# A change to a kernel

A Trainium2 kernel in raw Bass. Each change is traced through the code before it is run; then its result is given, and at the end why.

## The inputs

From the reference program:

~~~python
kernel_name = 'mk_conv_attn_hybrid_d2_conv_nchw768_r4_f5f95c'
~~~

The reference program's inputs, by name, type and shape:

~~~text
x: float32 [8, 192, 16, 16]
L0_conv_conv_w: float32 [192, 220]
L0_conv_conv_b: float32 [192]
L1_attn_wq: float32 [192, 192]
L1_attn_wk: float32 [192, 192]
L1_attn_wv: float32 [192, 192]
L1_ffn_Wg: float32 [8, 192]
L1_ffn_bg: float32 [8]
L1_ffn_W1: float32 [8, 469, 192]
L1_ffn_W2: float32 [8, 469, 192]
L1_ffn_W3: float32 [8, 192, 469]
~~~

## The kernel

This version passes the check below. Parts that the changes do not touch are left out, as marked.

~~~python
from contextlib import ExitStack
import concourse.bass as bass
from concourse import mybir
F32 = mybir.dt.float32
F32R = mybir.dt.float32r
BF16 = mybir.dt.bfloat16
I32 = mybir.dt.int32
U32 = mybir.dt.uint32
ALU = mybir.AluOpType
ACT = mybir.ActivationFunctionType
AX_X = mybir.AxisListType.X
P = 128
IMAGES = 8
SIDE = 16
PIX = SIDE * SIDE
C = 192
CA, CB = P, C - P
HALVES = PIX // P
TILES = IMAGES * HALVES
GROUPS = 32
KERNEL = 7
REACH = KERNEL // 2
NEAR = P + 4 * SIDE
EDGE = REACH * SIDE + REACH
REACHED = 2 * EDGE + 1
TAPS = REACHED + 1
GROW = NEAR + EDGE
SHEAR = GROW + 1
HALF_SPAN = P * SHEAR
IMAGE_SPAN = HALVES * HALF_SPAN
SKEW = P - (PIX - NEAR) - EDGE
LAG = 4
QUARTER = TILES // 4
GANGS = ((0, 1), (1, 4), (4, 8))
PADDED = EDGE + PIX + EDGE
EXPERTS = 8
F = 469
FE = F + 1
FT = 4
W12 = 2 * FE
W3C = FT * C
STAGE = 2 * W12 + W3C
WALL = 3 * W12 + 2 * W3C
SLOTS = TILES + EXPERTS - 1
PAD = P
REGION = TILES * P + PAD
EMPTY = EXPERTS * REGION
NO_TOKEN = 1 << 20
ROW = C + 4
EPS_NORM = 1e-12
EPS = 1e-5
NEG = -1e30
SM_SCALE = float(C) ** -0.5
AHEAD = 2
# ... lines 55 to 66 left out
def build(nc, x_cm, x_tm, small1, small2, w_all, out):
    xs = nc.dram_tensor("token_rows", (EMPTY + P, ROW), F32).ap()
    near = nc.dram_tensor("near_rows", (IMAGES * IMAGE_SPAN + HALF_SPAN,), F32).ap()
    norms = nc.dram_tensor("pixel_norms", (IMAGES * PADDED,), F32).ap()
    top = ExitStack()
    with top:
        def sb(name, shape, dt=F32, ctx=top):
            return ctx.enter_context(nc.sbuf_tensor(name, shape, dt))
        def sem(name):
            return top.enter_context(nc.semaphore(name))
        bank = [top.enter_context(nc.psum_tensor(f"bank{i}", [P, 512], F32)) for i in range(8)]
        rows = sb("rows", [P, SLOTS, ROW])
        s2 = sb("small2_sb", [P, S2N])
        stage = sb("stage", [P, 2, STAGE])
        mH = sb("mH", [P, 4 * CA], F32R)
        mL = sb("mL", [P, 2 * CA], F32R)
        vwH = sb("vwH", [P, 2 * C], F32R)
        vwL = sb("vwL", [P, C], F32R)
        tri_sb = sb("tri_sb", [P, 2 * P], BF16)
        eps_c = sb("eps_c", [P, 1])
        run = sb("run", [P, EXPERTS])
        posi = sb("posi", [P, TILES], I32)
        def c2(name):
            return s2[:, S2[name][0]:S2[name][1]]
        ident = c2("id")
        early = ExitStack()
        early.enter_context(nc.sbuf_tensor("early_gap", [P, WALL], F32R))
        xcm = sb("xcm", [P, IMAGES, 2, PIX], ctx=early)
        s1 = sb("small1_sb", [P, S1N], ctx=early)
        f32t = sb("f32t", [P, 2, 2, PIX], ctx=early)
# ... lines 97 to 115 left out
        rn = sb("rn", [P, TILES], ctx=early)
        root = sb("root", [P, TILES], ctx=early)
        emptyt = sb("emptyt", [P, ROW], ctx=early)
        early.close()
        middle = ExitStack()
        middle.enter_context(nc.sbuf_tensor("middle_gap", [P, (EXPERTS - 1) * WALL], F32R))
        xn = sb("xn", [P, HALVES, 2 * CA], ctx=middle)
        XH = sb("XH", [P, 2, 2, PIX], F32R, middle)
        XL = sb("XL", [P, 2, 2, PIX], F32R, middle)
        UH = sb("UH", [P, 2, 2, PIX], F32R, middle)
        uAl = sb("uAl", [P, 2, PIX], F32R, middle)
        V = sb("V", [P, 2, HALVES, C], ctx=middle)
        sc_sb = sb("scores_sb", [P, 3 * P], ctx=middle)
        Pr = sb("probs", [P, 3 * P], ctx=middle)
        PT = sb("probs_t", [P, 3 * P], ctx=middle)
        xn2 = sb("xn2", [P, HALVES, C], ctx=middle)
        x2T = sb("x2T", [P, 2, PIX], ctx=middle)
        tstat = sb("tstat", [P, TILES, 6], ctx=middle)
        ln1 = sb("ln1", [P, TILES, 2], ctx=middle)
        ln2 = sb("ln2", [P, HALVES, 2], ctx=middle)
        lnv = sb("lnv", [P, HALVES], ctx=middle)
        rs0 = sb("rs0", [P, HALVES], ctx=middle)
        newt = sb("newt", [P, 2, TILES], ctx=middle)
        logs = sb("logs", [P, TILES], ctx=middle)
        guess = sb("guess", [P, TILES], ctx=middle)
        rsum = sb("rsum", [P, 2], ctx=middle)
        nmx = sb("nmx", [P, 2], ctx=middle)
        ssum = sb("ssum", [P, 2], ctx=middle)
        lg = sb("lg", [P, 2, EXPERTS], ctx=middle)
        gmx = sb("gmx", [P, 2], ctx=middle)
        oh = sb("oh", [P, 2, EXPERTS], BF16, middle)
        pos = sb("pos", [P, 2], ctx=middle)
        middle.close()
        wall = sb("wall", [P, EXPERTS, WALL], F32R)
        xf = sb("xf", [P, 2 * CA])
        FH = sb("FH", [P, 2, 2, P], F32R)
        FL = sb("FL", [P, 2, 2, P], F32R)
        gh = sb("gh", [P, 2, FT * P])
        HH = sb("HH", [P, 2, FT, P], F32R)
        HL = sb("HL", [P, 2, FT, P], F32R)
# ... lines 156 to 163 left out
        slot_row = sb("slot_row", [P, SLOTS], I32)
        def on(t, k):
            return not isinstance(t, int) or 0 <= t - k < IMAGES
        def c1(name):
            return s1[:, S1[name][0]:S1[name][1]]
# ... lines 169 to 177 left out
        prep_ready, m_ready, m_split, wsplit_hi, small_split = sem("prep_ready"), sem("m_ready"), sem("m_split"), sem("wsplit_hi"), sem("small_split")
# ... lines 179 to 201 left out
        def _(sp):
            def load_images(g):
                a, z = GANGS[g]
                sp.dma_start(xcm[:, a:z].rearrange("p b t x -> p b (t x)"), x_cm[a:z].rearrange("b p x -> p b x")).then_inc(cm_in[g], 16)
# ... lines 206 to 211 left out
            sp.dma_start(s1[:, conv0:attn0], small1[:, conv0:attn0]).then_inc(small1_in, 16)
            sp.dma_start(rows[:, 0:TILES, 0:C], x_tm).then_inc(tm_in, 16)
            sp.dma_start(s1[:, attn0:S1N], small1[:, attn0:S1N]).then_inc(attn_in, 16)
            sp.wait_ge(empty_ready, 1)
# ... lines 216 to 220 left out
            def weights_in(e):
                sp.dma_start(stage[:, e % 2], w_all[e]).then_inc(stage_in[e % 2], 16)
            def norms_to(b):
                sp.wait_ge(rn_ready, b + 1)
                at = PADDED * b + EDGE
                sp.dma_start(norms[at:at + PIX].rearrange("(h p) -> p h", p=P), rn[:, HALVES * b:HALVES * (b + 1)], allow_slow_non_contiguous=True).then_inc(norms_out[b % 2], 16)
            def norms_from(b):
                sp.wait_ge(norms_out[b % 2], 16 * (b // 2 + 1))
                sp.wait_ge(pads_out, 32)
                if b >= 2:
                    sp.wait_ge(masked, b - 1)
                window = bass.AP(tensor=norms.tensor, offset=PADDED * b, ap=[[1, REACHED], [1, PIX]])
                sp.dma_start(rnh[0:REACHED, b % 2], window).then_inc(rnh_in[b % 2], 16)
            def gram_to(b):
                sp.wait_ge(gram_taken, b + 1)
                at = IMAGE_SPAN * b
                to = near[at:at + IMAGE_SPAN].rearrange("(h x) -> h x", h=HALVES)[:, 0:P * GROW].rearrange("h (p c) -> p h c", c=GROW)
                sp.dma_start(to, gram[:, b % 2]).then_inc(near_out[b % 2], 16)
            def taps_from(b):
                if b >= 2:
                    sp.wait_ge(taps_t_ready, b - 1)
                sp.wait_ge(near_out[b % 2], 16 * (b // 2 + 1))
                at = IMAGE_SPAN * b
                of = near[at:at + HALVES * (HALF_SPAN + SKEW)].rearrange("(h x) -> h x", h=HALVES)[:, 0:HALF_SPAN].rearrange("h (p c) -> p h c", c=SHEAR)
                sp.dma_start(taps[:, b % 2, :, 0:REACHED], of[:, :, 0:REACHED]).then_inc(taps_in[b % 2], 16)
# ... lines 246 to 255 left out
            for e in range(2, EXPERTS):
                sp.wait_ge(wall_lo, e - 1)
                sp.wait_ge(wall_q, e - 1)
                weights_in(e)
            sp.wait_ge(scattered, 16 * TILES)
            sp.wait_ge(empty_out, 16 * (EXPERTS + 1))
            sp.wait_ge(table_ready, 1)
            def load_slot(j, par, k):
                if k is not None:
                    sp.wait_ge(slot_in[par], 16 * k)
                sp.wait_ge(table_ready, 1)
                off = sp.value_load(slot_row[0:1, bass.ds(j, 1)], min_val=0, max_val=EMPTY)
                sp.dma_start(rows[:, bass.ds(j, 1), :].rearrange("p a c -> p (a c)"), xs[bass.ds(off, P), :]).then_inc(slot_in[par], 16)
            for j in range(2):
                load_slot(j, j, None)
            with sp.Fori(1, SLOTS // 2) as i:
                for par in range(2):
                    load_slot(2 * i + par, par, i)
            load_slot(SLOTS - 1, (SLOTS - 1) % 2, (SLOTS - 1) // 2)
            for par in range(2):
                sp.wait_ge(out_sent[par], 16 * ((SLOTS + 1 - par) // 2))
        @block.gpsimd
        def _(pool):
            nc.gpsimd.memset(root[:], -0.5).then_inc(filled, 1)
            nc.gpsimd.memset(emptyt[:], 0.0).then_inc(filled, 1)
            nc.gpsimd.memset(gram[:].rearrange("p b h c -> p (b h c)"), 0.0).then_inc(filled, 1)
            nc.gpsimd.memset(taps[:].rearrange("p b h c -> p (b h c)"), 1.0).then_inc(filled, 1)
            nc.gpsimd.memset(rnm[:].rearrange("p b x -> p (b x)"), 1.0).then_inc(filled, 1)
            pool.wait_ge(filled, 2)
            nc.gpsimd.iota(emptyt[:, C + 2:C + 3].bitcast(I32), pattern=[[0, 1]], base=NO_TOKEN, channel_multiplier=0).then_inc(empty_ready, 1)
            nc.gpsimd.iota(rows[:, 0:TILES, C + 2].bitcast(I32), pattern=[[P, TILES]], base=0, channel_multiplier=1).then_inc(filled, 1)
            nc.gpsimd.memset(rows[:, 0:TILES, C + 3], 0.0).then_inc(filled, 1)
            def group_root(g):
                a, z = GANGS[g]
                pool.wait_ge(gvar_ready, g + 1)
                r = grs[:, a:z].rearrange("p b t -> p (b t)")
                nc.gpsimd.tensor_tensor(r, gvar[:, a:z].rearrange("p b t -> p (b t)"), root[:, 2 * a:2 * z], ALU.pow).then_inc(gstd_ready, 1)
                pool.wait_ge(gstd_ready, g + 1)
                nc.gpsimd.tensor_tensor(gnb[:, a:z], mv[:, a:z, :, 0], grs[:, a:z], ALU.mult).then_inc(gnorm_ready, 1)
            def pixel_root(b):
                at = slice(HALVES * b, HALVES * (b + 1))
                pool.wait_ge(ssq_ready, b + 1)
                nc.gpsimd.tensor_scalar(ssq[:, at], ssq[:, at], EPS_NORM * EPS_NORM, None, ALU.max).then_inc(ssq_kept, 1)
                pool.wait_ge(ssq_kept, b + 1)
                nc.gpsimd.tensor_tensor(rn[:, at], ssq[:, at], root[:, at], ALU.pow).then_inc(rn_ready, 1)
            def mask_norms(b):
                pool.wait_ge(rnh_in[b % 2], 16 * (b // 2 + 1))
                pool.wait_ge(small1_in, 16)
                if b >= 2:
                    pool.wait_ge(taps_copied, b - 1)
                nc.gpsimd.tensor_tensor(rnm[0:REACHED, b % 2], rnh[0:REACHED, b % 2], c1("beside")[0:REACHED], ALU.mult).then_inc(masked, 1)
            group_root(0)
            group_root(1)
            for i in range(1, IMAGES + 3):
                if i == 3:
                    group_root(2)
                if i <= IMAGES:
                    pixel_root(i - 1)
                if i >= 3:
                    mask_norms(i - 3)
            pool.wait_ge(conv_taken, IMAGES)
            pool.wait_ge(empty_out, 16 * (EXPERTS + 1))
            def scatter_tokens(b):
                pool.wait_ge(pos_ready, b + 1 + AHEAD)
                for h in range(HALVES):
                    j = 2 * b + h
                    pool.indirect_dma_start(out=xs, out_offset=bass.IndirectOffsetOnAxis(ap=posi[:, j:j + 1].bitcast(U32), axis=0),
                                            in_=rows[:, j], in_offset=None,
                                            bounds_check=EMPTY - 1, oob_is_err=False).then_inc(scattered, 16)
            def weights_lo(e, par):
                pool.wait_ge(wall_hi, e + 1)
                pool.wait_ge(tm_in, 16)
                w = wall[:, e]
                nc.gpsimd.tensor_tensor(w[:, W12:2 * W12], stage[:, par, 0:W12], w[:, 0:W12].bitcast(F32), ALU.subtract)
                w3 = w[:, 3 * W12:WALL].rearrange("p (k s c) -> p k s c", s=2, c=C)
                nc.gpsimd.tensor_tensor(w3[:, :, 1], stage[:, par, 2 * W12:STAGE].rearrange("p (k c) -> p k c", c=C),
                                        w3[:, :, 0].bitcast(F32), ALU.subtract).then_inc(wall_lo, 1)
            for t in range(1, IMAGES + 3):
                if t >= 3:
                    pool.wait_ge(pos_ready, t - 2 + AHEAD)
                if t < EXPERTS:
                    weights_lo(t - 1, 1 - t % 2)
                if t >= 3:
                    scatter_tokens(t - 3)
            weights_lo(EXPERTS - 1, (EXPERTS - 1) % 2)
            pool.sem_inc(yo_free, AHEAD)
            def send_slot(j, par):
                if j:
                    pool.wait_ge(out_sent[1 - par], 16 * ((j + 1) // 2))
                    pool.sem_inc(yo_free, 1)
                pool.wait_ge(y_taken, j + 1 + AHEAD)
                pool.wait_ge(tm_in, 16)
                pool.indirect_dma_start(out=out, out_offset=bass.IndirectOffsetOnAxis(ap=rows[:, j, C + 2:C + 3].bitcast(U32), axis=0),
                                        in_=yo[:, par], in_offset=None, bounds_check=TILES * P - 1, oob_is_err=False).then_inc(out_sent[par], 16)
            for j in range(SLOTS):
                send_slot(j, j % 2)
        @block.scalar
        def _(sc):
            sc.preload_act_table_set("natural_log_exp_and_others")
            def norm_pixels(b):
                if b >= 2:
                    sc.wait_ge(fl_ready, b - 1)
                for t in range(2):
                    ins = nc.scalar.activation(f32t[:, b % 2, t], xcm[:, b, t], ACT.Identity, scale=grs[:, b, t:t + 1], bias=gnb[:, b, t:t + 1])
                ins.then_inc(f_ready, 1)
            def high_pixels(b):
                sc.wait_ge(f_ready, b + 1)
                if b > LAG:
                    sc.wait_ge(conv_ready, b - LAG)
                nc.scalar.activation(f2[:, b % (LAG + 1), :, 0], f32t[:, b % 2], ACT.Copy).then_inc(fh_ready, 1)
            def take_gram(b):
                sc.wait_ge(gram_ready, b + 1)
                sc.wait_ge(rn_ready, b + 1)
                sc.wait_ge(filled, 3)
                if b >= 2:
                    sc.wait_ge(near_out[b % 2], 16 * (b // 2))
                for h in range(HALVES):
                    j, c0 = HALVES * b + h, EDGE * (1 - h)
                    ins = nc.scalar.activation(gram[:, b % 2, h, c0:c0 + NEAR], bank[4 + b % 2][:, NEAR * h:NEAR * (h + 1)], ACT.Copy, scale=rn[:, j:j + 1])
                ins.then_inc(gram_taken, 1)
            for i in range(IMAGES + 2):
# ... lines 377 to 384 left out
                    sc.wait_ge(small1_in, 16)
                    nc.scalar.activation(cfH[:], c1("cf"), ACT.Copy).then_inc(wsplit_hi, 1)
                    sc.wait_ge(wtap_ready, 1)
                    nc.scalar.activation(wtap[:], bank[1][0:TAPS, 0:C], ACT.Copy).then_inc(wtap_copied, 1)
            sc.wait_ge(m_ready, 1)
            nc.scalar.activation(mH[:], bank[2][:], ACT.Copy).then_inc(m_split, 1)
            sc.wait_ge(attn_in, 16)
            nc.scalar.activation(vwH[:], c1("wv"), ACT.Copy).then_inc(m_split, 1)
            sc.wait_ge(empty_out, 16 * (EXPERTS + 1))
            for s in (xn_ready, rs_ready, xh_ready, exp_ready, x2_copied, uh_ready, pt_copied, v_copied):
                sc.sem_inc(s, AHEAD)
            def weights_hi(part, e, par, loaded):
                if part == 0:
                    sc.wait_ge(conv_taken, IMAGES)
                    sc.wait_ge(stage_in[par], 16 * loaded)
                    sc.sem_inc(held, 1)
                w = wall[:, bass.ds(e, 1), :].rearrange("p a c -> p (a c)")
                if part == 0:
                    nc.scalar.activation(w[:, 0:W12], stage[:, par, 0:W12], ACT.Copy)
                elif part == 1:
                    nc.scalar.activation(w[:, 2 * W12:3 * W12], stage[:, par, W12:2 * W12], ACT.Copy)
                else:
                    w3 = w[:, 3 * W12:WALL].rearrange("p (k s c) -> p k s c", s=2, c=C)
                    nc.scalar.activation(w3[:, :, 0], stage[:, par, 2 * W12:STAGE].rearrange("p (k c) -> p k c", c=C), ACT.Copy).then_inc(wall_hi, 1)
            def step(t, par, loaded):
                if isinstance(t, int) and t == 1:
                    sc.wait_ge(ln1_ready, 2)
                if on(t, 0):
                    sc.wait_ge(xt_ready, t + 1 + AHEAD)
                    nc.scalar.activation(XH[:, par].rearrange("p t x -> p (t x)"), bank[0][:], ACT.Copy).then_inc(xh_ready, 1)
                if on(t, 1):
                    sc.wait_ge(max_ready, t + AHEAD)
                    nc.scalar.activation(Pr[:, 0:P], sc_sb[:, 0:P], ACT.Exp, scale=-1.0, bias=nmx[:, 0:1], accum_out=ssum[:, 0:1])
                    nc.scalar.activation(Pr[:, P:3 * P], sc_sb[:, P:3 * P], ACT.Exp, scale=-1.0, bias=nmx[:, 1:2],
                                         accum_out=ssum[:, 1:2]).then_inc(exp_ready, 1)
                if on(t, 0):
                    sc.wait_ge(u_ready, t + 1 + AHEAD)
                    nc.scalar.activation(UH[:, par].rearrange("p t x -> p (t x)"), bank[1][:], ACT.Copy).then_inc(uh_ready, 1)
                if on(t, 2):
                    sc.wait_ge(var_ready, t - 1 + AHEAD)
                    sc.wait_ge(rs_ready, t - 2 + AHEAD)
                    nc.scalar.activation(lnv[:], ln2[:, :, 1], ACT.Ln, bias=eps_c[:, 0:1]).then_inc(ln_ready, 1)
                    sc.wait_ge(ln_ready, t - 1)
                    nc.scalar.activation(rs0[:], lnv[:], ACT.Exp, scale=-0.5).then_inc(rs_ready, 1)
                if on(t, 1):
                    sc.wait_ge(pt_ready, t + AHEAD)
                    nc.scalar.activation(PT[:], bank[4][:, 0:3 * P], ACT.Copy).then_inc(pt_copied, 1)
                if on(t, -1):
                    norm_image(t)
                if on(t, 0):
                    sc.wait_ge(v_ready, t + 1 + AHEAD)
                    nc.scalar.activation(V[:, par].rearrange("p h c -> p (h c)"), bank[2][:, 0:HALVES * C], ACT.Copy).then_inc(v_copied, 1)
                if loaded is not None:
                    weights_hi(0, t - 1, 1 - par, loaded)
                if loaded is not None:
                    weights_hi(1, t - 1, 1 - par, loaded)
                if on(t, 2):
                    sc.wait_ge(t2t_ready, t - 1 + AHEAD)
                    nc.scalar.activation(x2T[:].rearrange("p t x -> p (t x)"), bank[6][:], ACT.Copy).then_inc(x2_copied, 1)
                if loaded is not None:
                    weights_hi(2, t - 1, 1 - par, loaded)
            def norm_image(t):
                sc.wait_ge(xt_ready, t + 1 + AHEAD)
                sc.sem_inc(held, 1)
                for h in range(HALVES):
                    j = 2 * t + (2 + h)
                    src = rows[:, bass.ds(j, 1), 0:C].rearrange("p a c -> p (a c)")
                    nb, rs = (ln1[:, bass.ds(j, 1), k:k + 1].rearrange("p a k -> p (a k)") for k in range(2))
                    nc.scalar.activation(xn[:, h, 0:C], src, ACT.Identity, scale=rs, bias=nb)
                    ins = nc.scalar.activation(xn[:, h, C:2 * CA], src[:, CA:C], ACT.Identity, scale=rs, bias=nb)
                ins.then_inc(xn_ready, 1)
            def guess_factors(lo, hi, n):
                sc.wait_ge(ln1_var, n)
                nc.scalar.activation(logs[:, lo:hi], ln1[:, lo:hi, 1], ACT.Ln, bias=eps_c[:, 0:1]).then_inc(ln1_log, 1)
                sc.wait_ge(ln1_log, n)
                nc.scalar.activation(guess[:, lo:hi], logs[:, lo:hi], ACT.Exp, scale=-0.5).then_inc(ln1_guess, 1)
            guess_factors(0, QUARTER, 1)
            sc.wait_ge(ln1_ready, 1)
# ... lines 463 to 470 left out
            for t in range(IMAGES - 1, IMAGES + 3):
                step(t, t % 2, (t - 1) // 2 + 1 if t < IMAGES else None)
            sc.wait_ge(pos_ready, IMAGES + AHEAD)
            for part in range(3):
                weights_hi(part, EXPERTS - 1, (EXPERTS - 1) % 2, EXPERTS // 2)
# ... lines 476 to 478 left out
            def ffn_step(j, par, back, mid, nxt):
                if back:
                    sc.wait_ge(gt_ready, j + AHEAD)
                    nc.scalar.activation(HH[:, 1 - par].rearrange("p k x -> p (k x)"), bank[5][:], ACT.Copy).then_inc(hh_ready, 1)
                if mid:
                    sc.wait_ge(h1_ready, j + 1 + AHEAD)
                    nc.scalar.activation(gh[:, par, 0:FE], bank[1 + 2 * par][:, 0:FE], ACT.Silu).then_inc(silu_ready, 1)
                if nxt:
                    sc.wait_ge(fxt_ready, j + 2 + AHEAD)
                    nc.scalar.activation(FH[:, 1 - par].rearrange("p t x -> p (t x)"), bank[0][:, 0:2 * P], ACT.Copy).then_inc(fh2_ready, 1)
# ... lines 489 to 497 left out
        def _(ve):
            steps = [0]
            def link(ins):
                steps[0] += 1
                ins.then_inc(dve, 1)
                ve.wait_ge(dve, steps[0])
            nc.vector.memset(eps_c[:], EPS).then_inc(prep_ready, 1)
            def low_parts(hi, lo, raw, width):
                nc.vector.tensor_tensor(lo[:], raw[:, 0:width], hi[:, 0:width].bitcast(F32), ALU.subtract)
                return nc.vector.tensor_tensor(hi[CB:P, width:2 * width], raw[CB:P, width:2 * width],
                                               hi[CB:P, width:2 * width].bitcast(F32), ALU.subtract)
            def image_stats(g, a, z):
                ve.wait_ge(cm_in[g], 16)
                for b in range(a, z):
                    for t in range(2):
                        ins = nc.vector.bn_stats(gst[:, b, t], xcm[:, b, t])
                return ins
            def moments(g):
                a, z = GANGS[g]
                st = gst[:, a:z].rearrange("p b t (e k) -> p (b t) e k", k=3)
                m = mq[:, a:z].rearrange("p b t e k -> p (b t) e k")
                s = msq[:, a:z].rearrange("p b t e -> p (b t) e")
                nc.vector.tensor_scalar(m[:, :, :, 0], st[:, :, :, 1], -1.0, None, ALU.mult)
                link(nc.vector.tensor_tensor(s, st[:, :, :, 1], st[:, :, :, 1], ALU.mult))
                nc.vector.scalar_tensor_tensor(out=m[:, :, :, 1], in0=st[:, :, :, 2], scalar=2.0 / PIX, in1=s,
                                               op0=ALU.mult, op1=ALU.add).then_inc(gstat_in, 1)
            def group_factors(g):
                a, z = GANGS[g]
                n = z - a
                ve.wait_ge(gstat_ready, g + 1)
                for t in range(2):
                    c0 = 8 * a + 4 * n * t
                    ins = nc.vector.tensor_reduce(mv[:, a:z, t], bank[0][:, c0:c0 + 4 * n].rearrange("p (b e k) -> p b k e", e=2, k=2), AX_X, ALU.add)
                link(ins)
                link(nc.vector.tensor_tensor(gvar[:, a:z], mv[:, a:z, :, 0], mv[:, a:z, :, 0], ALU.mult))
                nc.vector.scalar_tensor_tensor(out=gvar[:, a:z], in0=mv[:, a:z, :, 1], scalar=EPS, in1=gvar[:, a:z],
                                               op0=ALU.add, op1=ALU.subtract).then_inc(gvar_ready, 1)
            def split_pixels(b):
                par = b % (LAG + 1)
                ve.wait_ge(fh_ready, b + 1)
                if b >= 2:
                    ve.wait_ge(gram_ready, b - 1)
                nc.vector.tensor_tensor(f2[:, par, :, 1], f32t[:, b % 2], f2[:, par, :, 0].bitcast(F32), ALU.subtract).then_inc(fl_ready, 1)
                nc.vector.tensor_copy(fQ[0:CB, b % 2], f2[0:CB, par, 1, 0].bitcast(F32))
                ve.wait_ge(fl_ready, b + 1)
                nc.vector.tensor_copy(fQ[CB:P, b % 2], f2[CB:P, par, 1, 1].bitcast(F32)).then_inc(fq_ready, 1)
            def pixel_squares(b):
                ve.wait_ge(gram_ready, b + 1)
                ve.wait_ge(small2_in, 16)
                for h in range(HALVES):
                    c0 = NEAR * h + (NEAR - P) * h
                    ins = nc.vector.tensor_tensor_reduce(out=diag[:, b % LAG, h], in0=bank[4 + b % 2][:, c0:c0 + P], in1=ident, scale=1.0, scalar=0.0,
                                                         op0=ALU.mult, op1=ALU.add, accum_out=ssq[:, HALVES * b + h:HALVES * b + h + 1])
                ins.then_inc(ssq_ready, 1)
            def scale_taps(b):
                ve.wait_ge(taps_t_ready, b + 1)
                ve.wait_ge(masked, b + 1)
                if b >= 2:
                    ve.wait_ge(conv_ready, b - 1)
                nc.vector.tensor_tensor(tapsT[:, b % 2], bank[3][0:TAPS, 0:PIX], rnm[0:TAPS, b % 2], ALU.mult).then_inc(taps_copied, 1)
            def take_conv(b):
                ve.wait_ge(conv_ready, b + 1)
                ve.wait_ge(tm_in, 16)
                dst = rows[:, HALVES * b:HALVES * (b + 1), 0:C]
                nc.vector.tensor_tensor(dst, bank[6 + b % 2][:, 0:HALVES * C].rearrange("p (h c) -> p h c", c=C), dst, ALU.add).then_inc(conv_taken, 1)
            link(image_stats(0, *GANGS[0]))
            moments(0)
# ... lines 565 to 581 left out
                    ve.wait_ge(wsplit_hi, 1)
                    low_parts(cfH, cfL, c1("cf"), C).then_inc(small_split, 1)
                if i == 2:
                    group_factors(2)
                if i == IMAGES + 1:
                    ve.wait_ge(m_split, 2)
                    low_parts(mH, mL, bank[2], 2 * CA)
                    low_parts(vwH, vwL, c1("wv"), C).then_inc(attn_split, 1)
            ve.wait_ge(empty_out, 16 * (EXPERTS + 1))
            for s in (var_ready, o_taken, xn2_ready, xl_ready, max_ready, ul_ready, oh_ready, t2_ready, pos_ready):
                ve.sem_inc(s, AHEAD)
            ve.wait_ge(small2_in, 16)
            nc.vector.tensor_copy(tri_sb[:], c2("tri"))
            nc.vector.tensor_copy(run[:], c2("base"))
            LINKS = 18
            def hold():
                ve.sem_inc(held, 1)
            def newton(link, x, y, to, t):
                link(nc.vector.tensor_tensor(t, y, y, ALU.mult))
                link(nc.vector.scalar_tensor_tensor(out=t, in0=t, scalar=-0.5, in1=x, op0=ALU.mult, op1=ALU.mult))
                return nc.vector.scalar_tensor_tensor(out=to, in0=t, scalar=1.5, in1=y, op0=ALU.add, op1=ALU.mult)
            def token_stats(lo, hi):
                for j in range(lo, hi):
                    ins = nc.vector.bn_stats(tstat[:, j], rows[:, j, 0:C])
                link(ins)
                for j in range(lo, hi):
                    ins = nc.vector.bn_aggr(ln1[:, j], tstat[:, j])
                ins.then_inc(ln1_var, 1)
            def token_factors(lo, hi, n):
                x, t, y = newt[:, 0, lo:hi], newt[:, 1, lo:hi], ln1[:, lo:hi, 1]
                ve.wait_ge(ln1_var, n)
                link(nc.vector.tensor_scalar(x, y, EPS, None, ALU.add))
                ve.wait_ge(ln1_guess, n)
                link(newton(link, x, guess[:, lo:hi], y, t))
                nc.vector.scalar_tensor_tensor(out=ln1[:, lo:hi, 0], in0=ln1[:, lo:hi, 0], scalar=-1.0, in1=y,
                                               op0=ALU.mult, op1=ALU.mult).then_inc(ln1_ready, 1)
            ve.wait_ge(conv_taken, IMAGES)
            token_stats(0, QUARTER)
            token_factors(0, QUARTER, 1)
            def step(t, par, weights=True):
                done = [0]
                def link(ins):
                    done[0] += 1
                    ins.then_inc(dve2, 1)
                    ve.wait_ge(dve2, LINKS * t + done[0])
                wide = [P, HALVES, EXPERTS]
                if on(t, 2):
                    ve.wait_ge(o_ready, t - 1 + AHEAD)
                    link(nc.vector.reciprocal(rsum[:], ssum[:]))
                if on(t, 0):
                    ve.wait_ge(xh_ready, t + 1 + AHEAD)
                    nc.vector.tensor_tensor(XL[:, par].rearrange("p t x -> p (t x)"), bank[0][:],
                                            XH[:, par].rearrange("p t x -> p (t x)").bitcast(F32), ALU.subtract).then_inc(xl_ready, 1)
                if isinstance(t, int) and t == 0:
                    token_stats(QUARTER, TILES)
                if on(t, 1):
                    ve.wait_ge(s_ready, t + AHEAD)
                    hold()
                    nc.vector.tensor_tensor_reduce(out=sc_sb[:, 0:P], in0=bank[3][:, 0:P], in1=c2("mask")[:, 0:P], scale=-SM_SCALE, scalar=-NEG,
                                                   op0=ALU.add, op1=ALU.min, accum_out=nmx[:, 0:1])
                    nc.vector.tensor_tensor_reduce(out=sc_sb[:, P:3 * P], in0=bank[3][:, P:3 * P], in1=c2("mask")[:, P:3 * P], scale=-SM_SCALE,
                                                   scalar=-NEG, op0=ALU.add, op1=ALU.min, accum_out=nmx[:, 1:2]).then_inc(max_ready, 1)
                if on(t, 2):
                    for h in range(HALVES):
                        row = rows[:, bass.ds(2 * t + (h - 4), 1), 0:C].rearrange("p a c -> p (a c)")
                        ins = nc.vector.scalar_tensor_tensor(out=row, in0=bank[5][:, C * h:C * (h + 1)], scalar=rsum[:, h:h + 1], in1=row,
                                                             op0=ALU.mult, op1=ALU.add)
                    ins.then_inc(o_taken, 1)
                    ve.wait_ge(o_taken, t - 1 + AHEAD)
                    hold()
                    for h in range(HALVES):
                        ins = nc.vector.bn_stats(tstat[:, h], rows[:, bass.ds(2 * t + (h - 4), 1), 0:C].rearrange("p a c -> p (a c)"))
                    link(ins)
                    hold()
                    for h in range(HALVES):
                        ins = nc.vector.bn_aggr(ln2[:, h], tstat[:, h])
                    ins.then_inc(var_ready, 1)
                if on(t, 0):
                    ve.wait_ge(uh_ready, t + 1 + AHEAD)
                    nc.vector.tensor_tensor(uAl[:, par], bank[1][:, 0:PIX], UH[:, par, 0].bitcast(F32), ALU.subtract)
                    nc.vector.tensor_tensor(UH[CB:P, par, 1], bank[1][CB:P, PIX:2 * PIX], UH[CB:P, par, 1].bitcast(F32), ALU.subtract).then_inc(ul_ready, 1)
                if on(t, 2):
                    ve.wait_ge(var_ready, t - 1 + AHEAD)
                    link(nc.vector.tensor_scalar(newt[:, 0, 0:2], ln2[:, :, 1], EPS, None, ALU.add))
                    ve.wait_ge(rs_ready, t - 1 + AHEAD)
                    link(newton(link, newt[:, 0, 0:2], rs0[:], ln2[:, :, 1], newt[:, 1, 0:2]))
                    hold()
                    nc.vector.tensor_copy(rows[:, bass.ds(2 * t - 4, 2), C:C + 2], ln2[:]).then_inc(t2_ready, 1)
                    ve.wait_ge(t2t_ready, t - 2 + AHEAD)
                    for h in range(HALVES):
                        row = rows[:, bass.ds(2 * t + (h - 4), 1), 0:C].rearrange("p a c -> p (a c)")
                        ins = nc.vector.tensor_scalar(xn2[:, h], row, ln2[:, h, 0:1], ln2[:, h, 1:2], ALU.subtract, ALU.mult)
                    ins.then_inc(xn2_ready, 1)
                if on(t, 3):
                    ve.wait_ge(g_ready, t - 2 + AHEAD)
                    desc = c2("desc").rearrange("p (h e) -> p h e", h=2)
                    link(nc.vector.tensor_tensor(lg[:], bank[7][:, 0:2 * EXPERTS].rearrange("p (h e) -> p h e", h=2),
                                                 c2("bg").rearrange("p (h e) -> p h e", h=2), ALU.add))
                    link(nc.vector.tensor_reduce(gmx[:], lg[:], AX_X, ALU.max))
                    link(nc.vector.tensor_tensor(lg[:], lg[:], gmx[:].rearrange("p (h a) -> p h a", a=1).to_broadcast(wide), ALU.is_ge))
                    link(nc.vector.tensor_tensor(lg[:], lg[:], desc, ALU.mult))
                    link(nc.vector.tensor_reduce(gmx[:], lg[:], AX_X, ALU.max))
                    nc.vector.tensor_tensor(oh[:], lg[:], gmx[:].rearrange("p (h a) -> p h a", a=1).to_broadcast(wide), ALU.is_equal).then_inc(oh_ready, 1)
                if weights:
                    ve.wait_ge(wall_hi, t - 1)
                    w = wall[CB:P, bass.ds(t - 2, 1), 2 * W12:3 * W12].rearrange("p a c -> p (a c)")
                    nc.vector.tensor_tensor(w, stage[CB:P, par, W12:2 * W12], w.bitcast(F32), ALU.subtract).then_inc(wall_q, 1)
                if on(t, 3):
                    ve.wait_ge(pf_ready, t - 2 + AHEAD)
                    r1 = run[:].rearrange("p (h e) -> p h e", h=1).to_broadcast(wide)
                    link(nc.vector.tensor_tensor(lg[:], bank[7][:, 2 * EXPERTS:4 * EXPERTS].rearrange("p (h e) -> p h e", h=2), r1, ALU.add))
                    link(nc.vector.tensor_tensor(lg[:], lg[:], oh[:], ALU.mult))
                    nc.vector.tensor_tensor(run[:], run[:], bank[7][:, 4 * EXPERTS:5 * EXPERTS], ALU.add)
                    link(nc.vector.tensor_reduce(pos[:], lg[:], AX_X, ALU.add))
                    hold()
                    nc.vector.tensor_copy(posi[:, bass.ds(2 * t - 6, 2)], pos[:]).then_inc(pos_ready, 1)
                if done[0] < LINKS:
                    ve.sem_inc(dve2, LINKS - done[0])
                assert done[0] <= LINKS
            for t in range(3):
                step(t, t % 2, t > 1)
                if t == 0:
                    token_factors(QUARTER, TILES, 2)
            with ve.Fori(1, IMAGES // 2 - 1) as i:
                for u in range(2):
                    step(2 * i + (u + 1), 1 - u)
            for t in range(IMAGES - 1, IMAGES + 3):
                step(t, t % 2, t <= IMAGES)
            ve.wait_ge(pos_ready, IMAGES + AHEAD)
            link(nc.vector.scalar_tensor_tensor(out=tiles_i[:], in0=run[:], scalar=float(P - 1), in1=c2("base"), op0=ALU.add, op1=ALU.subtract))
            link(nc.vector.tensor_scalar(tiles_i[:], tiles_i[:], P.bit_length() - 1, None, ALU.logical_shift_right))
            nc.vector.tensor_copy(tiles_f[:], tiles_i[:])
            link(nc.vector.tensor_copy(ends[:, 0], tiles_i[:]))
            for n, d in enumerate((1, 2, 4)):
                a, z = n % 2, 1 - n % 2
                nc.vector.tensor_copy(ends[:, z, 0:d], ends[:, a, 0:d])
                link(nc.vector.tensor_tensor(ends[:, z, d:EXPERTS], ends[:, a, d:EXPERTS], ends[:, a, 0:EXPERTS - d], ALU.add))
            starts = ends[:, 0]
            link(nc.vector.tensor_tensor(starts, ends[:, 1], tiles_f[:], ALU.subtract))
            wide = [P, SLOTS, EXPERTS]
            slot = c2("slot")[:, 0:SLOTS]
            slot3 = slot.rearrange("p (j a) -> p j a", a=1).to_broadcast(wide)
            def over_slots(v):
                return v.rearrange("p (a e) -> p a e", a=1).to_broadcast(wide)
# ... lines 726 to 737 left out
            raw, w = stage[:, (EXPERTS - 1) % 2], wall[:, EXPERTS - 1]
            nc.vector.tensor_tensor(w[CB:P, 2 * W12:3 * W12], raw[CB:P, W12:2 * W12], w[CB:P, 2 * W12:3 * W12].bitcast(F32), ALU.subtract).then_inc(wall_q, 1)
            for s in (fx_ready, fl2_ready, gh_ready, hl_ready, y_taken):
                ve.sem_inc(s, AHEAD)
            def norm_slot(j, par, loaded):
                ve.wait_ge(slot_in[par], 16 * loaded)
                ve.wait_ge(fxt_ready, j + AHEAD)
                row = rows[:, bass.ds(j, 1), :].rearrange("p a c -> p (a c)")
                mean, rs = row[:, C:C + 1], row[:, C + 1:C + 2]
                nc.vector.tensor_scalar(xf[:, 0:C], row[:, 0:C], mean, rs, ALU.subtract, ALU.mult)
                nc.vector.tensor_scalar(xf[:, C:2 * CA], row[:, CA:C], mean, rs, ALU.subtract, ALU.mult).then_inc(fx_ready, 1)
            def ffn_step(j, par, back, mid, nxt, after=None):
                if back:
                    ve.wait_ge(hh_ready, j + AHEAD)
                    nc.vector.tensor_tensor(HL[:, 1 - par].rearrange("p k x -> p (k x)"), bank[5][:],
                                            HH[:, 1 - par].rearrange("p k x -> p (k x)").bitcast(F32), ALU.subtract).then_inc(hl_ready, 1)
                if mid:
                    ve.wait_ge(h_ready, j + 1 + AHEAD)
                    ve.wait_ge(silu_ready, j + 1 + AHEAD)
                    nc.vector.tensor_tensor(gh[:, par, 0:FE], gh[:, par, 0:FE], bank[2 + 2 * par][:, 0:FE], ALU.mult).then_inc(gh_ready, 1)
                if nxt:
                    ve.wait_ge(fh2_ready, j + 2 + AHEAD)
                    nc.vector.tensor_tensor(FL[:, 1 - par].rearrange("p t x -> p (t x)"), bank[0][:, 0:2 * P],
                                            FH[:, 1 - par].rearrange("p t x -> p (t x)").bitcast(F32), ALU.subtract).then_inc(fl2_ready, 1)
                if after is not None:
                    norm_slot(j + 2, par, after)
                if back:
# ... lines 765 to 767 left out
                    row = rows[:, bass.ds(j - 1, 1), 0:C].rearrange("p a c -> p (a c)")
                    nc.vector.tensor_tensor(yo[:, 1 - par], y[:, C:2 * C], row, ALU.add).then_inc(dve3, 1)
                    ve.wait_ge(dve3, j)
                    nc.vector.tensor_tensor(yo[:, 1 - par], yo[:, 1 - par], y[:, 0:C], ALU.add).then_inc(y_taken, 1)
            norm_slot(0, 0, 1)
            ffn_step(-1, 1, False, False, True, 1)
# ... lines 774 to 783 left out
        def _(pe):
            gm = c1("gm").rearrange("p (t n) -> p t n", t=2)
            def group_sums(g):
                a, z = GANGS[g]
                n = z - a
                pe.wait_ge(gstat_in, g + 1)
                for m in range(2):
                    c0 = 8 * a + 4 * n * m
                    for t in range(2):
                        mm = nc.tensor.matmul(bank[0][:, c0:c0 + 4 * n], gm[:, t, CA * m:CA * (m + 1)],
                                              mq[:, a:z, t, :, :].rearrange("p b e k -> p b (e k)"), start=(t == 0), stop=(t == 1))
                mm.then_inc(gstat_ready, 1)
            def products(dst, xh_a, xl_a, xh_b, xl_b, y_a, yl_a, y_q, more=False):
                nc.tensor.matmul(dst, xh_a, y_a, start=True, stop=False)
                nc.tensor.matmul(dst, xh_a, yl_a, start=False, stop=False)
                nc.tensor.matmul(dst, xl_a, y_a, start=False, stop=False)
                nc.tensor.matmul(dst, xh_b, y_q, start=False, stop=False)
                return nc.tensor.matmul(dst, xl_b, y_q, start=False, stop=not more)
            def turn_taps(b):
                pe.wait_ge(taps_in[b % 2], 16 * (b // 2 + 1))
                pe.wait_ge(filled, 4)
                if b:
                    pe.wait_ge(taps_copied, b)
                for h in range(HALVES):
                    mm = nc.tensor.transpose(bank[3][0:TAPS, P * h:P * (h + 1)], taps[:, b % 2, h], ident)
                mm.then_inc(taps_t_ready, 1)
# ... lines 810 to 821 left out
            def conv_taps(b):
                pe.wait_ge(taps_copied, b + 1)
                for h in range(HALVES):
                    mm = nc.tensor.matmul(bank[6 + b % 2][:, C * h:C * (h + 1)], tapsT[:, b % 2, P * h:P * (h + 1)], wtap[:], start=False, stop=(h == HALVES - 1))
                mm.then_inc(conv_ready, 1)
# ... lines 827 to 870 left out
            def step(t, par):
                old = 1 - par
                if on(t, 1):
                    pe.wait_ge(ul_ready, t + AHEAD)
                    pe.wait_ge(max_ready, t - 1 + AHEAD)
                    for h in range(HALVES):
                        q, k = slice(P * h, P * (h + 1)), slice(0, P * (h + 1))
# ... lines 878 to 885 left out
                if on(t, 0):
                    pe.wait_ge(xl_ready, t + 1 + AHEAD)
                    pe.wait_ge(ul_ready, t + AHEAD)
                    for m in range(2):
                        dst = bank[1][:, PIX * m:PIX * (m + 1)]
# ... lines 891 to 898 left out
                if on(t, 1):
                    pe.wait_ge(exp_ready, t + AHEAD)
                    pe.wait_ge(pt_copied, t - 1 + AHEAD)
                    for k in range(3):
                        mm = nc.tensor.transpose(bank[4][:, P * k:P * (k + 1)], Pr[:, P * k:P * (k + 1)], ident)
                    mm.then_inc(pt_ready, 1)
                if on(t, 0):
                    pe.wait_ge(v_copied, t + AHEAD)
                    for h in range(HALVES):
                        q = slice(P * h, P * (h + 1))
# ... lines 909 to 911 left out
                if on(t, 3):
                    pe.wait_ge(x2_copied, t - 2 + AHEAD)
                    pe.wait_ge(pos_ready, t - 3 + AHEAD)
                    wg = c2("wg")
                    for h in range(HALVES):
# ... lines 917 to 920 left out
                if on(t, 1):
                    pe.wait_ge(pt_copied, t + AHEAD)
                    pe.wait_ge(v_copied, t + AHEAD)
                    pe.wait_ge(o_taken, t - 1 + AHEAD)
                    nc.tensor.matmul(bank[5][:, 0:C], PT[:, 0:P], V[:, old, 0], start=True, stop=True)
                    nc.tensor.matmul(bank[5][:, C:2 * C], PT[:, P:2 * P], V[:, old, 0], start=True, stop=False)
                    nc.tensor.matmul(bank[5][:, C:2 * C], PT[:, 2 * P:3 * P], V[:, old, 1], start=False, stop=True).then_inc(o_ready, 1)
                if on(t, 2):
                    pe.wait_ge(xn2_ready, t - 1 + AHEAD)
                    pe.wait_ge(x2_copied, t - 2 + AHEAD)
                    for part in range(2):
                        for h in range(HALVES):
# ... lines 933 to 935 left out
                if on(t, -1):
                    pe.wait_ge(xn_ready, t + 2 + AHEAD)
                    pe.wait_ge(xl_ready, t + 1 + AHEAD)
                    for part in range(2):
                        for h in range(HALVES):
# ... lines 941 to 943 left out
                if on(t, 3):
                    pe.wait_ge(oh_ready, t - 2 + AHEAD)
                    before, all_ = tri_sb[:, 0:P], tri_sb[:, P:2 * P]
                    e = 2 * EXPERTS
# ... lines 948 to 961 left out
            for s in (fxt_ready, h1_ready, h_ready, gt_ready, y_ready):
                pe.sem_inc(s, AHEAD)
            def ffn_step(j, par, back, mid, nxt, w_back=None):
                def expert(j):
                    pe.wait_ge(table_ready, 1)
                    e = pe.value_load(slot_expert[0:1, bass.ds(j, 1)], min_val=0, max_val=EXPERTS - 1)
                    def cols(p0, p1, c0, c1):
                        return wall[p0:p1, bass.ds(e, 1), c0:c1].rearrange("p a c -> p (a c)")
                    return cols
# ... lines 971 to 1018 left out
    def a_bb(m):
        return np.stack([m[:CA], np.concatenate([m[CA:], m[CA:]])], 1)
    def a_b0(m):
        return np.stack([m[:CA], np.concatenate([m[CA:], np.zeros_like(m[CA:])])], 1)
    def a_0b(m):
        return np.stack([m[:CA], np.concatenate([np.zeros_like(m[CA:]), m[CA:]])], 1)
    def cols_a_bb(m):
        return np.concatenate([m[:, :CA], m[:, CA:], m[:, CA:]], 1)
# ... lines 1027 to 1064 left out
def kernel(x, L0_conv_conv_w, L0_conv_conv_b, L1_attn_wq, L1_attn_wk, L1_attn_wv, L1_ffn_Wg, L1_ffn_bg, L1_ffn_W1, L1_ffn_W2, L1_ffn_W3):
# ... lines 1066 to 1072 left out
    for name, a in ins:
        arrays["in_" + name] = np.ascontiguousarray(a)
        args.append(nc.dram_tensor("in_" + name, a.shape, mybir.dt.from_np(a.dtype), kind="ExternalInput").ap())
    out = nc.dram_tensor("out_rows", (TILES * P, C), F32, kind="ExternalOutput").ap()
# ... lines 1077 to 1081 left out
~~~

## The check

Each version is built for the chip and then run in the instruction-level simulator with its race detector on. The run must end, and the outputs must be finite and agree with the reference within bounds. A version can fail by a data race, a semaphore race, a deadlock, NaN or inf, wrong values, a read of memory that it has not written, or a refusal by the build. The simulator fills memory that was never written with NaN and refuses most reads of bytes that still belong to an earlier tile.

## Change 1, to the kernel above

~~~diff
--- before.py
+++ after.py
@@ -84,6 +84,7 @@
         vwL = sb("vwL", [P, C], F32R)
         tri_sb = sb("tri_sb", [P, 2 * P], BF16)
         eps_c = sb("eps_c", [P, 1])
+        half_c = sb("half_c", [P, HALVES])
         run = sb("run", [P, EXPERTS])
         posi = sb("posi", [P, TILES], I32)
         def c2(name):
@@ -134,7 +135,6 @@
         ln1 = sb("ln1", [P, TILES, 2], ctx=middle)
         ln2 = sb("ln2", [P, HALVES, 2], ctx=middle)
         lnv = sb("lnv", [P, HALVES], ctx=middle)
-        rs0 = sb("rs0", [P, HALVES], ctx=middle)
         newt = sb("newt", [P, 2, TILES], ctx=middle)
         logs = sb("logs", [P, TILES], ctx=middle)
         guess = sb("guess", [P, TILES], ctx=middle)
@@ -277,6 +277,7 @@
         @block.gpsimd
         def _(pool):
             nc.gpsimd.memset(root[:], -0.5).then_inc(filled, 1)
+            nc.gpsimd.memset(half_c[:], -0.5).then_inc(prep_ready, 1)
             nc.gpsimd.memset(emptyt[:], 0.0).then_inc(filled, 1)
             nc.gpsimd.memset(gram[:].rearrange("p b h c -> p (b h c)"), 0.0).then_inc(filled, 1)
             nc.gpsimd.memset(taps[:].rearrange("p b h c -> p (b h c)"), 1.0).then_inc(filled, 1)
@@ -317,11 +318,19 @@
             pool.wait_ge(empty_out, 16 * (EXPERTS + 1))
             def scatter_tokens(b):
                 pool.wait_ge(pos_ready, b + 1 + AHEAD)
+                pool.wait_ge(t2_ready, b + 1 + AHEAD)
                 for h in range(HALVES):
                     j = 2 * b + h
                     pool.indirect_dma_start(out=xs, out_offset=bass.IndirectOffsetOnAxis(ap=posi[:, j:j + 1].bitcast(U32), axis=0),
                                             in_=rows[:, j], in_offset=None,
                                             bounds_check=EMPTY - 1, oob_is_err=False).then_inc(scattered, 16)
+            def token_root(b):
+                pool.wait_ge(var_ready, b + 1 + AHEAD)
+                nc.gpsimd.tensor_scalar(lnv[:], ln2[:, :, 1], EPS, None, ALU.add).then_inc(ln_ready, 1)
+                pool.wait_ge(ln_ready, b + 1)
+                nc.gpsimd.tensor_tensor(ln2[:, :, 1], lnv[:], half_c[:], ALU.pow).then_inc(rs_ready, 1)
+                pool.wait_ge(rs_ready, b + 1 + AHEAD)
+                nc.gpsimd.tensor_copy(rows[:, HALVES * b:HALVES * (b + 1), C:C + 2], ln2[:]).then_inc(t2_ready, 1)
             def weights_lo(e, par):
                 pool.wait_ge(wall_hi, e + 1)
                 pool.wait_ge(tm_in, 16)
@@ -330,11 +339,15 @@
                 w3 = w[:, 3 * W12:WALL].rearrange("p (k s c) -> p k s c", s=2, c=C)
                 nc.gpsimd.tensor_tensor(w3[:, :, 1], stage[:, par, 2 * W12:STAGE].rearrange("p (k c) -> p k c", c=C),
                                         w3[:, :, 0].bitcast(F32), ALU.subtract).then_inc(wall_lo, 1)
+            for s in (rs_ready, t2_ready):
+                pool.sem_inc(s, AHEAD)
             for t in range(1, IMAGES + 3):
                 if t >= 3:
                     pool.wait_ge(pos_ready, t - 2 + AHEAD)
                 if t < EXPERTS:
                     weights_lo(t - 1, 1 - t % 2)
+                if t <= IMAGES:
+                    token_root(t - 1)
                 if t >= 3:
                     scatter_tokens(t - 3)
             weights_lo(EXPERTS - 1, (EXPERTS - 1) % 2)
@@ -391,7 +404,7 @@
             sc.wait_ge(attn_in, 16)
             nc.scalar.activation(vwH[:], c1("wv"), ACT.Copy).then_inc(m_split, 1)
             sc.wait_ge(empty_out, 16 * (EXPERTS + 1))
-            for s in (xn_ready, rs_ready, xh_ready, exp_ready, x2_copied, uh_ready, pt_copied, v_copied):
+            for s in (xn_ready, xh_ready, exp_ready, x2_copied, uh_ready, pt_copied, v_copied):
                 sc.sem_inc(s, AHEAD)
             def weights_hi(part, e, par, loaded):
                 if part == 0:
@@ -420,12 +433,6 @@
                 if on(t, 0):
                     sc.wait_ge(u_ready, t + 1 + AHEAD)
                     nc.scalar.activation(UH[:, par].rearrange("p t x -> p (t x)"), bank[1][:], ACT.Copy).then_inc(uh_ready, 1)
-                if on(t, 2):
-                    sc.wait_ge(var_ready, t - 1 + AHEAD)
-                    sc.wait_ge(rs_ready, t - 2 + AHEAD)
-                    nc.scalar.activation(lnv[:], ln2[:, :, 1], ACT.Ln, bias=eps_c[:, 0:1]).then_inc(ln_ready, 1)
-                    sc.wait_ge(ln_ready, t - 1)
-                    nc.scalar.activation(rs0[:], lnv[:], ACT.Exp, scale=-0.5).then_inc(rs_ready, 1)
                 if on(t, 1):
                     sc.wait_ge(pt_ready, t + AHEAD)
                     nc.scalar.activation(PT[:], bank[4][:, 0:3 * P], ACT.Copy).then_inc(pt_copied, 1)
@@ -588,12 +595,12 @@
                     low_parts(mH, mL, bank[2], 2 * CA)
                     low_parts(vwH, vwL, c1("wv"), C).then_inc(attn_split, 1)
             ve.wait_ge(empty_out, 16 * (EXPERTS + 1))
-            for s in (var_ready, o_taken, xn2_ready, xl_ready, max_ready, ul_ready, oh_ready, t2_ready, pos_ready):
+            for s in (var_ready, o_taken, xn2_ready, xl_ready, max_ready, ul_ready, oh_ready, pos_ready):
                 ve.sem_inc(s, AHEAD)
             ve.wait_ge(small2_in, 16)
             nc.vector.tensor_copy(tri_sb[:], c2("tri"))
             nc.vector.tensor_copy(run[:], c2("base"))
-            LINKS = 18
+            LINKS = 14
             def hold():
                 ve.sem_inc(held, 1)
             def newton(link, x, y, to, t):
@@ -615,9 +622,14 @@
                 link(newton(link, x, guess[:, lo:hi], y, t))
                 nc.vector.scalar_tensor_tensor(out=ln1[:, lo:hi, 0], in0=ln1[:, lo:hi, 0], scalar=-1.0, in1=y,
                                                op0=ALU.mult, op1=ALU.mult).then_inc(ln1_ready, 1)
+            def low_tokens(t, par):
+                ve.wait_ge(xh_ready, t + 1 + AHEAD)
+                nc.vector.tensor_tensor(XL[:, par].rearrange("p t x -> p (t x)"), bank[0][:],
+                                        XH[:, par].rearrange("p t x -> p (t x)").bitcast(F32), ALU.subtract).then_inc(xl_ready, 1)
             ve.wait_ge(conv_taken, IMAGES)
             token_stats(0, QUARTER)
             token_factors(0, QUARTER, 1)
+            low_tokens(0, 0)
             def step(t, par, weights=True):
                 done = [0]
                 def link(ins):
@@ -628,10 +640,6 @@
                 if on(t, 2):
                     ve.wait_ge(o_ready, t - 1 + AHEAD)
                     link(nc.vector.reciprocal(rsum[:], ssum[:]))
-                if on(t, 0):
-                    ve.wait_ge(xh_ready, t + 1 + AHEAD)
-                    nc.vector.tensor_tensor(XL[:, par].rearrange("p t x -> p (t x)"), bank[0][:],
-                                            XH[:, par].rearrange("p t x -> p (t x)").bitcast(F32), ALU.subtract).then_inc(xl_ready, 1)
                 if isinstance(t, int) and t == 0:
                     token_stats(QUARTER, TILES)
                 if on(t, 1):
@@ -652,6 +660,7 @@
                     for h in range(HALVES):
                         ins = nc.vector.bn_stats(tstat[:, h], rows[:, bass.ds(2 * t + (h - 4), 1), 0:C].rearrange("p a c -> p (a c)"))
                     link(ins)
+                    ve.wait_ge(t2_ready, t - 2 + AHEAD)
                     hold()
                     for h in range(HALVES):
                         ins = nc.vector.bn_aggr(ln2[:, h], tstat[:, h])
@@ -661,12 +670,7 @@
                     nc.vector.tensor_tensor(uAl[:, par], bank[1][:, 0:PIX], UH[:, par, 0].bitcast(F32), ALU.subtract)
                     nc.vector.tensor_tensor(UH[CB:P, par, 1], bank[1][CB:P, PIX:2 * PIX], UH[CB:P, par, 1].bitcast(F32), ALU.subtract).then_inc(ul_ready, 1)
                 if on(t, 2):
-                    ve.wait_ge(var_ready, t - 1 + AHEAD)
-                    link(nc.vector.tensor_scalar(newt[:, 0, 0:2], ln2[:, :, 1], EPS, None, ALU.add))
                     ve.wait_ge(rs_ready, t - 1 + AHEAD)
-                    link(newton(link, newt[:, 0, 0:2], rs0[:], ln2[:, :, 1], newt[:, 1, 0:2]))
-                    hold()
-                    nc.vector.tensor_copy(rows[:, bass.ds(2 * t - 4, 2), C:C + 2], ln2[:]).then_inc(t2_ready, 1)
                     ve.wait_ge(t2t_ready, t - 2 + AHEAD)
                     for h in range(HALVES):
                         row = rows[:, bass.ds(2 * t + (h - 4), 1), 0:C].rearrange("p a c -> p (a c)")
@@ -686,6 +690,8 @@
                     ve.wait_ge(wall_hi, t - 1)
                     w = wall[CB:P, bass.ds(t - 2, 1), 2 * W12:3 * W12].rearrange("p a c -> p (a c)")
                     nc.vector.tensor_tensor(w, stage[CB:P, par, W12:2 * W12], w.bitcast(F32), ALU.subtract).then_inc(wall_q, 1)
+                if on(t, -1):
+                    low_tokens(t + 1, 1 - par)
                 if on(t, 3):
                     ve.wait_ge(pf_ready, t - 2 + AHEAD)
                     r1 = run[:].rearrange("p (h e) -> p h e", h=1).to_broadcast(wide)
~~~

### Trace

1. The diff in order.
- `half_c` [P, 2] F32 is added to the permanent allocations; `rs0` leaves `middle`.
- Pool gains a memset of `half_c` that increments `prep_ready`.
- `scatter_tokens` gains a wait on `t2_ready`.
- New `token_root(b)` on Pool touches `lnv`, `ln2`, `half_c`, `rows[.., C:C+2]`, `ln_ready`, `rs_ready`, `t2_ready`.
- Pool now adds AHEAD = 2 to `rs_ready` and `t2_ready`, and calls `token_root(t - 1)` for t = 1..8.
- Scalar loses the `rs_ready` pre-increment and the Ln/Exp pair of `step`.
- Vector loses the `t2_ready` pre-increment, the Newton block and the `rows[.., C:C+2]` copy; `LINKS` goes from 18 to 14; a `t2_ready` wait precedes `bn_aggr`.
- The `XL` subtraction becomes `low_tokens`, called once before `step(0)` and then inside each `step(t)` for image t+1, just before the second `on(t, 3)` block.

2. `half_c` and space. The new tensor is 8 bytes per partition and `rs0` frees 8 in another scope, so growth is tiny. Its only writer is the Pool memset and its only reader is Pool's own `pow`, which also sits behind `pool.wait_ge(conv_taken, IMAGES)`. Both instructions cover the same partitions, and `pool.wait_ge(filled, 2)`, which needs the later `emptyt` memset, stands between them.

3. Does the extra increment on `prep_ready` confuse a waiter? Vector increments it with `nc.vector.memset(eps_c[:], EPS).then_inc(prep_ready, 1)`, and Pool now does too. No wait on `prep_ready` is printed, so its effect cannot be settled here. It remains a possible semaphore race, no more.

4. `token_root` operands. `lnv`, `ln2`, `half_c` and `rows` are all SBUF, so Pool may touch them. `var + EPS` followed by `pow` with -0.5 gives the factor that Exp(-0.5 Ln) and Newton gave. Each dependent pair has a wait: `ln_ready` b+1 between add and pow, `rs_ready` b+3 between pow and copy. With b = 0: `rs_ready` starts at 2 and becomes 3; `t2_ready` becomes 3 after the copy.

5. Reuse of `ln2`. Vector at `step(2)` waits `t2_ready` >= 2 (the pre-increment), writes `ln2`, and raises `var_ready` to 3. Pool's `token_root(0)` then raises `t2_ready` to 3. At `step(3)` Vector waits `t2_ready` >= 3 before `bn_aggr` overwrites `ln2`. At `step(9)` it needs 9, which is `token_root(6)`. The Pool reads are ordered before the overwrite. Vector's `xn2` read waits `rs_ready` >= t+1, so `step(2)` needs 3, the finished pow.

6. Can Pool and Vector block each other there? Pool trip t = 1 does `weights_lo(0)` and `token_root(0)`, needing `var_ready` 3 from Vector `step(2)`; trip 2 needs 4 from `step(3)`. Trip 3 first waits `pos_ready` 3, from the end of Vector `step(3)`, which needs `rs_ready` 4, from trip 2. A middle trip t = 5 waits `pos_ready` 5, from `step(5)`, which needs `rs_ready` 6 from `token_root(3)`, trip 4. The last, trip 8, does `token_root(7)` for `step(9)` and earlier waits `pos_ready` 8 from `step(8)`. No cycle in these lines.

7. `LINKS`. A full middle step links reciprocal 1, `bn_stats` 1, router 5, position 3: 10. The removed block held 1 + 2 + 1 = 4 links, so 14 was the old count, and 14 is a safe bound with `sem_inc(dve2, LINKS - done[0])` padding it. Thresholds `LINKS * t + done[0]` stay consistent.

8. The moved `low_tokens`, first call. `low_tokens(0, 0)` waits `xh_ready` >= 3. Scalar's XH of image 0 needs `xt_ready` 3, from normalized rows 0 and 1, whose factors lie in `token_factors(0, QUARTER, 1)` (QUARTER = 4), already issued by Vector. This call can complete.

9. Second call, inside Vector `step(0)`. `on(0, -1)` tests 0 <= 1 < 8, true, so `low_tokens(1, 1)` runs and waits `xh_ready` >= 1 + 1 + 2 = 4. Starting from AHEAD = 2, image 0 gives 3, and 4 comes only from Scalar's XH copy of image 1, in Scalar `step(1)`.

10. What does Scalar `step(1)` need first? Its opening is `if isinstance(t, int) and t == 1:` / `sc.wait_ge(ln1_ready, 2)`, ahead of `if on(t, 0):` and the XH copy. The only printed increment of `ln1_ready` is at the end of `token_factors`. The first call gives 1. The second is in Vector's loop: `step(t, t % 2, t > 1)` then `if t == 0: token_factors(QUARTER, TILES, 2)`. It stands after `step(0)` returns, so behind the wait of step 9 in Vector's stream.

11. The cycle: Vector in `step(0)` waits `xh_ready` 4; Scalar at the top of `step(1)` waits `ln1_ready` 2; Vector gives that only after `step(0)`. Before the change, image 1's `XL` wait was in Vector `step(1)`, after `token_factors(QUARTER, TILES, 2)`, so the chain was open. Scalar's call sites for the first steps are left out; the guard for an integer t of 1 has a purpose only if that step is unrolled, and `norm_image(1)` there reads `ln1` rows 4 and 5, which the second `token_factors` writes.

12. Could another party break it? Tensor can finish image 1's transposes, since `norm_image(0)` uses rows 2 and 3 and `xl_ready` 3 is met by step 8; that only lets `xt_ready` reach 4. It does not release Scalar from `ln1_ready`. Pool meanwhile waits for `wall_hi` or `var_ready`, and so stops as well.

13. Weighing. The wait cycle in the first trip of the attention phase does not depend on timing. The `prep_ready` sharing is only a possible race, and no wait on it is printed. The forecast is that Vector and Scalar wait on each other for ever at the start of the attention loop.

Verdict before the run: it deadlocks (chance of passing: 3 in 100).

### Result

The version deadlocked.

~~~text
DeadlockException: Deadlock detected!
simulate(): machine quiescent with 6 timeline(s) still parked — deadlock:
  Core 0: ACT waits for DVE, DVE waits for ACT.
  The program has branches, so an instruction said to be still to come may never run.
  Core 0: ACT is stuck at I-831 (EventSemaphore, just before kernel.py:427): ln1_ready (Sem173) is 1 and must be >= 2. DVE I-1474 (TensorScalarPtr, kernel.py:623) would add 1, but comes 7 instructions after I-1462, where DVE is stuck.
  Core 0: DVE is stuck at I-1462 (TensorTensor, kernel.py:627): xh_ready (Sem149) is 3 and must be >= 4. ACT I-832 (Activation, kernel.py:427) would add 1, but comes 1 instruction after I-831, where ACT is stuck; 4 more instructions would add to it.
  Core 0: PE is stuck at I-2608 (EventSemaphore, just before kernel.py:899): xl_ready (Sem150) is 3 and must be >= 4. DVE I-1462 (TensorTensor, kernel.py:627) would add 1, but DVE is stuck at it; 4 more instructions would add to it.
  Core 0: SP is stuck at I-159 (EventSemaphore, just before kernel.py:222): wall_lo (Sem177) is 0 and must be >= 1. PL I-385 (TensorTensor, kernel.py:340) would add 1, but comes 2 instructions after I-383, where PL is stuck; 7 more instructions would add to it.
  Core 0: PL is stuck at I-383 (EventSemaphore, just before kernel.py:338): wall_hi (Sem176) is 0 and must be >= 1. ACT I-853 (Activation, kernel.py:421) would add 1, but comes 15 instructions after I-831, where ACT is stuck; 5 more instructions would add to it.
~~~

## Trying a fix

Steps 9 to 11 found it: DVE is parked in `low_tokens(1, 1)` inside `step(0)` with `xh_ready` 3 of 4, and ACT at `sc.wait_ge(ln1_ready, 2)` with 1. The missing increment, at line 623, ends `token_factors(QUARTER, TILES, 2)`, which must precede that wait; SP, PL and PE only follow.

~~~diff
--- before.py
+++ after.py
@@ -692,4 +692,6 @@
                     nc.vector.tensor_tensor(w, stage[CB:P, par, W12:2 * W12], w.bitcast(F32), ALU.subtract).then_inc(wall_q, 1)
                 if on(t, -1):
+                    if isinstance(t, int) and t == 0:
+                        token_factors(QUARTER, TILES, 2)
                     low_tokens(t + 1, 1 - par)
                 if on(t, 3):
@@ -707,6 +709,4 @@
             for t in range(3):
                 step(t, t % 2, t > 1)
-                if t == 0:
-                    token_factors(QUARTER, TILES, 2)
             with ve.Fori(1, IMAGES // 2 - 1) as i:
                 for u in range(2):
~~~

Vector now raises `ln1_ready` to 2 before it waits for image 1's XH. The factors still follow `step(0)`'s statistics and U work, and their `link` counts on `dve`, so `LINKS` is untouched. For later images, the `s_ready` wait protects the reused XL half, and Pool's waits form no printed cycle. The risk left is the shared `prep_ready`, on which no wait is printed, or a fault in `token_root`, never reached so far. Passing is likelier than not. Chance of passing: 82 in 100.

The patched version passed the check.

The pass confirms that nothing behind the deadlock fails in the simulator, the shared `prep_ready` and `token_root` included; the patched version was not run on a chip. The patch cures the fault and gives up no part of the change: in Vector's stream the second `token_factors` only moves ahead of image 1's XL split. Keeping `token_factors` in the loop and calling `low_tokens(1, 1)` after it would be another place.

## Why change 1 failed

The rule comes from the code: an engine cannot reach an increment that stands behind its own unmet wait. Before the change, image 1's XL subtraction stood in Vector's `step(1)`, after the second `token_factors`, so Scalar already had what the top of its own `step(1)` waits for. A chip would hang too (not run); the Trainium skill's page on debugging hangs lists unsatisfiable semaphore waits as a cause.

The trace in hindsight. Steps 9 to 11 decided it, and the message repeats their values.

Recounted: 10 links now and 14 before; `token_root(6)` gives `t2_ready` 9; `token_root(7)` waits `var_ready` 10.

Step 3 rested on no `prep_ready` wait being printed. The patched version keeps the `half_c` memset with its increment and passes, so no semaphore race is reported there; the same pass supports steps 4 to 7 in the simulator only. Step 11 noted that Scalar's first call sites are left out; the message confirms that ACT meets the `ln1_ready` wait before the XH copy.

To carry over. When a wait is moved earlier in one engine's stream, as with image t+1's XL split pulled into `step(t)`, trace what the awaited engine must pass first, and check that none of its waits needs an increment that the first engine issues later, one-off work between loop steps included.
